# A change to a kernel

A Trainium2 kernel in Tile for eight cores. Each change is traced through the code before it is run; then its result is given, and at the end why.

## The inputs

From the reference program:

~~~python
kernel_name = 'mk_flamingo_gated_d1_seqx_r4_1186a5'
~~~

The reference program's inputs, by name, type and shape, before any split over the cores:

~~~text
x: bfloat16 [32, 256, 256]
ctx_2048: bfloat16 [32, 77, 512]
g_xattn: bfloat16 [1]
g_ffn: bfloat16 [1]
L0_xattn_Wq: bfloat16 [256, 1024]
L0_xattn_Wkv: bfloat16 [512, 2048]
L0_xattn_null_kv: bfloat16 [2, 64]
L0_xattn_Wout: bfloat16 [1024, 256]
L0_xattn_ln_scale: bfloat16 [256]
L0_xattn_ln_bias: bfloat16 [256]
L0_ffn_Wr: bfloat16 [256, 32]
L0_ffn_br: bfloat16 [32]
L0_ffn_Wg_s: bfloat16 [256, 128]
L0_ffn_bg_s: bfloat16 [128]
L0_ffn_Wu_s: bfloat16 [256, 128]
L0_ffn_bu_s: bfloat16 [128]
L0_ffn_Wd_s: bfloat16 [128, 256]
L0_ffn_bd_s: bfloat16 [256]
L0_ffn_Wg: bfloat16 [32, 256, 128]
L0_ffn_bg: bfloat16 [32, 128]
L0_ffn_Wu: bfloat16 [32, 256, 128]
L0_ffn_bu: bfloat16 [32, 128]
L0_ffn_Wd: bfloat16 [32, 128, 256]
L0_ffn_bd: bfloat16 [32, 256]
~~~

## The kernel

This version passes the check below.

~~~python
import concourse.bass as bass
import concourse.tile as tile
from concourse import mybir
from concourse.kernels.custom_comms.mesh import tile_mesh_allgather_device
BF = mybir.dt.bfloat16
F32 = mybir.dt.float32
ALU = mybir.AluOpType
ACTF = mybir.ActivationFunctionType
AX = mybir.AxisListType
def input_shard_spec():
    ax = ("core_a", "core_b", "hbm")
    return {"x": (ax, None, None), "ctx_2048": (ax, None, None)}
def kernel(tc, ins, outs):
    nc = tc.nc
    ins = {k: v[tuple(slice(None) for _ in v.shape)] for k, v in ins.items()}
    out = outs[0][:, :, :]
    NB, J = 4, 78
    with (
        tc.sbuf_pool(name="per", bufs=1) as per,
        tc.sbuf_pool(name="rot", bufs=2) as rot,
        tc.psum_pool(name="ps", bufs=1) as ps,
        tc.tile_pool(name="dr", bufs=1, space=bass.MemoryType.DRAM) as dr,
    ):
        NBUF = {"w": 3, "a": 2, "x": 1, "y0": 1, "y1": 1}
        rings = {"w": [0, ["w"]], "a": [0, ["a", "y0", "a", "y1", "x"]]}
        marks = set()
        def P(ring, shape, dt, name):
            r = rings[ring]
            tag = r[1][r[0] % len(r[1])]
            r[0] += 1
            return ps.tile(shape, dt, tag=tag, bufs=NBUF[tag], name=name)
        def W(shape, dt=F32, name="w"):
            return P("w", shape, dt, name)
        def A(shape, dt=F32, name="a"):
            return P("a", shape, dt, name)
        cx = per.tile([77, 4, 512], BF, tag="cx", name="cx")
        cv = ins["ctx_2048"].rearrange("b m c -> m b c")
        nc.sync.dma_start(out=cx[:, :, 0:256], in_=cv[:, :, 0:256])
        nc.sync.dma_start(out=cx[:, :, 256:512], in_=cv[:, :, 256:512])
        nkt = per.tile([128, 1], BF, name="nkt")
        nkd = ins["L0_xattn_null_kv"].rearrange("t (d o) -> t d o", o=1)
        nc.scalar.dma_start(out=nkt[0:64, :], in_=nkd[0])
        nc.scalar.dma_start(out=nkt[64:128, :], in_=nkd[0])
        xs = per.tile([128, 8, 256], BF, name="xs")
        xv = ins["x"].rearrange("b (s p) d -> p (b s) d", p=128)
        wkv = per.tile([128, 4, 2048], BF, tag="wkv", name="wkv")
        wkv_d = ins["L0_xattn_Wkv"].rearrange("(k p) f -> p k f", p=128)
        nc.sync.dma_start(out=wkv[:, :, 0:256], in_=wkv_d[:, :, 0:256])
        nc.sync.dma_start(out=xs[:, 0:2], in_=xv[:, 0:2])
        nc.sync.dma_start(out=wkv[:, :, 256:512], in_=wkv_d[:, :, 256:512])
        nc.sync.dma_start(out=wkv[:, :, 512:1024], in_=wkv_d[:, :, 512:1024])
        wq = per.tile([128, 2, 1024], BF, name="wq")
        nc.sync.dma_start(out=wq[:], in_=ins["L0_xattn_Wq"].rearrange("(k p) f -> p k f", p=128))
        V = per.tile([J, NB, 16, 65], BF, name="V")
        nc.gpsimd.memset(V[:, :, :, 64:65], 1.0)
        nvd = ins["L0_xattn_null_kv"][1:2, :].unsqueeze(1).to_broadcast([1, 64, 64])
        nc.sync.dma_start(out=wkv[:, :, 1024:1536], in_=wkv_d[:, :, 1024:1536])
        nc.sync.dma_start(out=wkv[:, :, 1536:2048], in_=wkv_d[:, :, 1536:2048])
        nc.sync.dma_start(out=V[77:78, :, :, 0:64].rearrange("p b h d -> p (b h) d"), in_=nvd)
        nc.sync.dma_start(out=xs[:, 2:8], in_=xv[:, 2:8])
        wo = per.tile([128, 8, 256], BF, name="wo")
        nc.sync.dma_start(out=wo[:], in_=ins["L0_xattn_Wout"].rearrange("(k p) f -> p k f", p=128))
        gg = per.tile([128, 2], BF, name="gg")
        nc.sync.dma_start(out=gg[:, 0:1], in_=ins["g_xattn"].unsqueeze(0).to_broadcast([128, 1]))
        nc.sync.dma_start(out=gg[:, 1:2], in_=ins["g_ffn"].unsqueeze(0).to_broadcast([128, 1]))
        lsb = per.tile([128, 2, 256], BF, name="lsb")
        nc.sync.dma_start(out=lsb[:, 0, :], in_=ins["L0_xattn_ln_scale"].unsqueeze(0).to_broadcast([128, 256]))
        nc.sync.dma_start(out=lsb[:, 1, :], in_=ins["L0_xattn_ln_bias"].unsqueeze(0).to_broadcast([128, 256]))
        brb = per.tile([128, 32], BF, name="brb")
        nc.sync.dma_start(out=brb[:], in_=ins["L0_ffn_br"].unsqueeze(0).to_broadcast([128, 32]))
        wr = per.tile([128, 2, 32], BF, name="wr")
        nc.sync.dma_start(out=wr[:], in_=ins["L0_ffn_Wr"].rearrange("(p k) e -> p k e", k=2))
        bias_n = per.tile([66, 128], BF, name="bias_n")
        nc.sync.dma_start(out=bias_n[0:32, :], in_=ins["L0_ffn_bg"])
        nc.sync.dma_start(out=bias_n[32:33, :], in_=ins["L0_ffn_bg_s"].unsqueeze(0))
        nc.sync.dma_start(out=bias_n[33:65, :], in_=ins["L0_ffn_bu"])
        nc.sync.dma_start(out=bias_n[65:66, :], in_=ins["L0_ffn_bu_s"].unsqueeze(0))
        wg = per.tile([128, 33, 2, 128], BF, name="wg")
        wu = per.tile([128, 33, 2, 128], BF, name="wu")
        wd = per.tile([128, 33, 256], BF, name="wd")
        nc.sync.dma_start(out=wg[:, 32], in_=ins["L0_ffn_Wg_s"].rearrange("(p k) i -> p k i", k=2))
        nc.sync.dma_start(out=wu[:, 32], in_=ins["L0_ffn_Wu_s"].rearrange("(p k) i -> p k i", k=2))
        nc.sync.dma_start(out=wd[:, 32], in_=ins["L0_ffn_Wd_s"])
        bda = per.tile([33, 256], BF, name="bda")
        nc.sync.dma_start(out=bda[0:32, :], in_=ins["L0_ffn_bd"])
        nc.sync.dma_start(out=bda[32:33, :], in_=ins["L0_ffn_bd_s"].unsqueeze(0))
        for s in range(0, 32, 8):
            nc.sync.dma_start(out=wg[:, s:s + 8], in_=ins["L0_ffn_Wg"][s:s + 8].rearrange("e (p k) i -> p e k i", k=2))
            nc.sync.dma_start(out=wu[:, s:s + 8], in_=ins["L0_ffn_Wu"][s:s + 8].rearrange("e (p k) i -> p e k i", k=2))
            nc.sync.dma_start(out=wd[:, s:s + 8], in_=ins["L0_ffn_Wd"][s:s + 8].rearrange("e i h -> i e h"))
        zero = per.tile([128, 512], BF, name="zero")
        nc.vector.memset(zero[:], 0.0)
        warm = W([128, 512], name="warm")
        for _ in range(8):
            nc.tensor.matmul(warm[:], lhsT=zero[:, 0:128], rhs=zero[:], start=True, stop=True)
        ident = per.tile([128, 128], BF, name="ident")
        nc.vector.memset(ident[:], 0.0)
        nc.gpsimd.affine_select(out=ident[:], in_=ident[:], compare_op=ALU.not_equal, fill=1.0,
                                base=0, pattern=[[-1, 128]], channel_multiplier=1)
        mhalf = per.tile([128, 2], F32, name="mhalf")
        nc.vector.memset(mhalf[:], -0.5)
        wT = per.tile([33, 1024], BF, name="wT")
        wdram = dr.tile([32, 1024], BF, name="wdram")
        xnT = per.tile([128, 2, 1024], BF, name="xnT")
        x1 = per.tile([128, 8, 256], F32, name="x1")
        cT = per.tile([128, 4, NB * 77], BF, name="cT")
        kT = per.tile([128, 8, NB, J], BF, name="kT")
        sel = per.tile([128, 8, J], BF, name="sel")
        mwide = per.tile([128, 8, 128], BF, name="mwide")
        bgu = per.tile([128, 66], F32, name="bgu")
        bgh = per.tile([128, 33], F32, name="bgh")
        tg = per.tile([128, 2], F32, name="tg")
        ls2 = per.tile([128, 256], F32, name="ls2")
        lb2 = per.tile([128, 256], F32, name="lb2")
        nc.vector.memset(sel[:], 0.0)
        nc.vector.memset(mwide[:], 0.0)
        nc.vector.memset(wT[32:33, :], 1.0)
        def const1():
            for base in (0, -64):
                nc.gpsimd.affine_select(out=sel[:], in_=sel[:], compare_op=ALU.not_equal, fill=-1.0,
                                        base=base, pattern=[[-1, 8], [0, J]], channel_multiplier=1)
        def const2():
            nc.scalar.activation(out=tg[:], in_=gg[:], func=ACTF.Tanh)
            nc.vector.tensor_scalar(out=ls2[:], in0=lsb[:, 0, :], scalar1=tg[:, 0:1], scalar2=None, op0=ALU.mult)
            nc.vector.tensor_scalar(out=lb2[:], in0=lsb[:, 1, :], scalar1=tg[:, 0:1], scalar2=None, op0=ALU.mult)
        def biasT():
            pb = A([128, 66], BF, name="pb")
            nc.tensor.transpose(out=pb[:], in_=bias_n[:], identity=ident[0:66, 0:66])
            nc.vector.tensor_copy(out=bgu[:], in_=pb[:])
            nc.vector.tensor_scalar(out=bgh[:], in0=pb[:, 0:33], scalar1=0.5, scalar2=None, op0=ALU.mult)
        pows = [None]
        def ln_stats(src, n, eps, tag):
            st = rot.tile([128, n, 6], F32, tag=tag + "st", name="st")
            mv = rot.tile([128, n, 2], F32, tag=tag + "mv", name="mv", bufs=4)
            rs = rot.tile([128, n], F32, tag=tag + "rs", name="rs", bufs=4)
            for i, s in enumerate(src):
                nc.vector.bn_stats(out=st[:, i, :], in_=s)
                nc.vector.bn_aggr(out=mv[:, i, :], in_=st[:, i, :])
            nc.gpsimd.tensor_scalar(out=rs[:], in0=mv[:, :, 1], scalar1=float(eps), scalar2=None, op0=ALU.add)
            pows[0] = nc.gpsimd.tensor_tensor(out=rs[:], in0=rs[:], in1=mhalf[:, 0:n], op=ALU.pow)
            return mv, rs
        def ln1_stats(b):
            mv, rs = ln_stats([xs[:, 2 * b + i, :] for i in range(2)], 2, 1e-5, "l1")
            xn = rot.tile([128, 2, 256], BF, tag="xn", name="xn")
            for i in range(2):
                nc.vector.tensor_scalar(out=xn[:, i, :], in0=xs[:, 2 * b + i, :], scalar1=mv[:, i, 0:1],
                                        scalar2=rs[:, i:i + 1], op0=ALU.subtract, op1=ALU.mult)
            xns[b] = xn
        xns = {}
        def ln1(b):
            xn = xns[b]
            pt = A([128, 2, 256], BF, name="pt")
            for i in range(2):
                for k in range(2):
                    nc.tensor.transpose(out=pt[:, k, i * 128:(i + 1) * 128], in_=xn[:, i, k * 128:(k + 1) * 128],
                                        identity=ident[:])
            nc.vector.tensor_copy(out=xnT[:, :, b * 256:(b + 1) * 256], in_=pt[:])
        def ctxT():
            nc.vector.tensor_copy(out=kT[:, :, :, 77], in_=nkt[:].unsqueeze(2).to_broadcast([128, 8, NB]))
            for kk in range(2):
                pc = W([128, 2, NB, 78], BF, name="pc")
                for k in range(2):
                    for b in range(NB):
                        c0 = (2 * kk + k) * 128
                        nc.tensor.transpose(out=pc[:, k, b, 0:77], in_=cx[:, b, c0:c0 + 128], identity=ident[0:77, 0:77])
                nc.scalar.copy(out=cT[:, 2 * kk:2 * kk + 2].rearrange("p k (b j) -> p (k b) j", j=77),
                               in_=pc[:, :, :, 0:77].rearrange("p k b j -> p (k b) j"))
        def kproj(m):
            pk = W([128, NB, 77], name="pk")
            for k in range(4):
                mm = nc.tensor.matmul(pk[:].rearrange("p b j -> p (b j)"), lhsT=wkv[:, k, m * 128:(m + 1) * 128],
                                 rhs=cT[:, k], start=k == 0, stop=k == 3)
            nc.scalar.copy(out=kT[:, m, :, 0:77], in_=pk[:])
            return mm
        def vproj0(hh):
            pv = W([77, 512], name="pv")
            for k in range(4):
                nc.tensor.matmul(pv[:], lhsT=cT[:, k, 0:77], rhs=wkv[:, k, 1024 + hh * 512:1024 + (hh + 1) * 512],
                                 start=k == 0, stop=k == 3)
            nc.scalar.copy(out=V[0:77, 0, hh * 8:(hh + 1) * 8, 0:64], in_=pv[:].rearrange("p (h d) -> p h d", h=8))
        def vproj(c, hh):
            r0, nr = c * 128, (128, 103)[c]
            pv = W([128, 512], name="pv")
            for k in range(4):
                nc.tensor.matmul(pv[0:nr, :], lhsT=cT[:, k, 77 + r0:77 + r0 + nr],
                                 rhs=wkv[:, k, 1024 + hh * 512:1024 + (hh + 1) * 512], start=k == 0, stop=k == 3)
            vs = rot.tile([128, 512], BF, tag="vs", name="vs")
            nc.scalar.copy(out=vs[0:nr, :], in_=pv[0:nr, :])
            for b in range(1, 4):
                lo, hi = max(r0, (b - 1) * 77), min(r0 + nr, b * 77)
                if lo < hi:
                    nc.sync.dma_start(out=V[lo - (b - 1) * 77:hi - (b - 1) * 77, b, hh * 8:(hh + 1) * 8, 0:64],
                                      in_=vs[lo - r0:hi - r0, :].rearrange("p (h d) -> p h d", h=8))
        qTs = {}
        def qproj(b, j):
            if j == 0:
                qTs[b] = rot.tile([128, 8, 256], BF, tag="qT", name="qT", bufs=3)
            pq = A([128, 2, 256], name="pq")
            for i in range(2):
                m = 2 * j + i
                for k in range(2):
                    nc.tensor.matmul(pq[:, i, :], lhsT=wq[:, k, m * 128:(m + 1) * 128],
                                     rhs=xnT[:, k, b * 256:(b + 1) * 256], start=k == 0, stop=k == 1)
            nc.scalar.mul(out=qTs[b][:, 2 * j:2 * j + 2, :], in_=pq[:], mul=0.125)
        def attn(b):
            for j in range(4):
                qproj(b, j)
                yield
            qT = qTs[b]
            mT = rot.tile([128, 256], BF, tag="mT", name="mT")
            for tt in range(2):
                t = 2 * b + tt
                for q in range(2):
                    ss = [A([128, 4, J], name="s%d" % o) for o in range(2)]
                    for i in range(4):
                        p = 4 * q + i
                        for o in range(2):
                            nc.tensor.matmul(ss[o][:, i, :], lhsT=qT[64 * o:64 * o + 64, p, tt * 128:(tt + 1) * 128],
                                             rhs=kT[64 * o:64 * o + 64, p, b, :], start=True, stop=True)
                    for o in range(2):
                        nc.vector.reduce_max(out=mwide[:, t, 64 * o + 4 * q:64 * o + 4 * q + 4], in_=ss[o][:], axis=AX.X)
                    yield
            pm = A([128, 256], BF, name="pm")
            for tt in range(2):
                nc.tensor.transpose(out=pm[:, tt * 128:(tt + 1) * 128], in_=mwide[:, 2 * b + tt, :], identity=ident[:])
            nc.vector.tensor_copy(out=mT[:], in_=pm[:])
            yield
            eT = rot.tile([J, 8, 2, 256], BF, tag="eT", name="eT")
            for q in range(4):
                ss = [A([J, 512], name="sT%d" % o) for o in range(2)]
                for i in range(2):
                    p = 2 * q + i
                    for o in range(2):
                        nc.tensor.matmul(ss[o][:, i * 256:(i + 1) * 256], lhsT=kT[64 * o:64 * o + 64, p, b, :],
                                         rhs=qT[64 * o:64 * o + 64, p, :], start=True, stop=False)
                    for o in range(2):
                        nc.tensor.matmul(ss[o][:, i * 256:(i + 1) * 256], lhsT=sel[64 * o:64 * o + 64, p, :],
                                         rhs=mT[64 * o:64 * o + 64, :], start=False, stop=True)
                for o in range(2):
                    act_chain(nc.scalar.activation, out=eT[:, 2 * q:2 * q + 2, o, :],
                              in_=ss[o][:].rearrange("p (i t) -> p i t", i=2), func=ACTF.Exp)
            marks.add(b)
            yield
            obs = []
            with tc.issue_after(pows[0].ins):
                for t in (2 * b, 2 * b + 1):
                    nc.gpsimd.tensor_tensor(out=x1[:, t, :], in0=xs[:, t, :], in1=lb2[:], op=ALU.add)
            for tt in range(2):
                ob = rot.tile([128, 16, 64], BF, tag="ob", name="ob")
                obs.append(ob)
                for h0, g in ((0, 6), (6, 6), (12, 4)):
                    po = A([128, g, 65], name="po")
                    for i in range(g):
                        h = h0 + i
                        nc.tensor.matmul(po[:, i, :], lhsT=eT[:, h // 2, h % 2, tt * 128:(tt + 1) * 128],
                                         rhs=V[:, b, h, :], start=True, stop=True)
                    rr = rot.tile([128, g], F32, tag="rr%d" % g, name="rr")
                    nc.vector.reciprocal(out=rr[:], in_=po[:, :, 64])
                    nc.vector.tensor_tensor(out=ob[:, h0:h0 + g, :], in0=po[:, :, 0:64],
                                            in1=rr[:].unsqueeze(2).to_broadcast([128, g, 64]), op=ALU.mult)
                    yield
            oTs = []
            for tt in range(2):
                pt = A([128, 8, 128], BF, name="pt2")
                obf = obs[tt][:].rearrange("p h d -> p (h d)")
                for k in range(8):
                    nc.tensor.transpose(out=pt[:, k, :], in_=obf[:, k * 128:(k + 1) * 128], identity=ident[:])
                oT = rot.tile([128, 8, 128], BF, tag="oT", name="oT")
                nc.scalar.copy(out=oT[:], in_=pt[:])
                oTs.append(oT)
                yield
            x2 = rot.tile([128, 2, 256], BF, tag="x2", name="x2")
            for tt in range(2):
                t = 2 * b + tt
                px = A([128, 256], name="px")
                for k in range(8):
                    nc.tensor.matmul(px[:], lhsT=oTs[tt][:, k, :], rhs=wo[:, k, :], start=k == 0, stop=k == 7)
                mv, rs = ln_stats([px[:]], 1, 1e-6, "lo")
                tmp = rot.tile([128, 256], F32, tag="tmp", name="tmp")
                nc.vector.scalar_tensor_tensor(out=tmp[:], in0=px[:], scalar=mv[:, 0, 0:1], in1=ls2[:],
                                               op0=ALU.subtract, op1=ALU.mult)
                nc.vector.scalar_tensor_tensor(out=x1[:, t, :], in0=tmp[:], scalar=rs[:, 0:1], in1=x1[:, t, :],
                                               op0=ALU.mult, op1=ALU.add)
                yield
            mv, rs = ln_stats([x1[:, 2 * b + i, :] for i in range(2)], 2, 1e-5, "l2")
            for tt in range(2):
                t = 2 * b + tt
                nc.vector.tensor_scalar(out=x2[:, tt, :], in0=x1[:, t, :], scalar1=mv[:, tt, 0:1], scalar2=rs[:, tt:tt + 1],
                                        op0=ALU.subtract, op1=ALU.mult)
            yield
            p2 = A([128, 2, 256], BF, name="p2")
            for tt in range(2):
                for k in range(2):
                    nc.tensor.transpose(out=p2[:, k, tt * 128:(tt + 1) * 128], in_=x2[:, tt, k::2], identity=ident[:])
            nc.vector.tensor_copy(out=x2T[:, :, b * 256:(b + 1) * 256], in_=p2[:])
            yield
            pl = A([128, 2, 32], name="pl")
            for tt in range(2):
                t = 2 * b + tt
                for k in range(2):
                    nc.tensor.matmul(pl[:, tt, :], lhsT=x2T[:, k, t * 128:(t + 1) * 128], rhs=wr[:, k, :],
                                     start=k == 0, stop=k == 1)
            lg = rot.tile([128, 2, 32], F32, tag="lg", name="lg")
            nc.vector.tensor_tensor(out=lg[:], in0=pl[:], in1=brb[:].unsqueeze(1).to_broadcast([128, 2, 32]), op=ALU.add)
            af = rot.tile([128, 2, 32], F32, tag="af", name="af")
            nc.scalar.activation(out=lg[:], in_=lg[:], func=ACTF.Tanh, scale=0.5)
            nc.vector.tensor_scalar(out=af[:], in0=lg[:], scalar1=0.5, scalar2=0.5, op0=ALU.mult, op1=ALU.add)
            m8 = rot.tile([128, 2, 8], F32, tag="m8", name="m8")
            rp = rot.tile([128, 2, 32], F32, tag="rp", name="rp")
            sm = rot.tile([128, 2], F32, tag="sm", name="sm")
            for tt in range(2):
                nc.vector.max(out=m8[:, tt, :], in_=af[:, tt, :])
                nc.vector.match_replace(out=rp[:, tt, :], in_to_replace=m8[:, tt, :], in_values=af[:, tt, :], imm_value=0.0)
            nc.vector.reduce_sum(out=sm[:], in_=m8[:], axis=AX.X)
            nc.vector.tensor_scalar(out=sm[:], in0=sm[:], scalar1=1e-9, scalar2=None, op0=ALU.add)
            nc.vector.reciprocal(out=sm[:], in_=sm[:])
            nc.vector.tensor_tensor(out=af[:], in0=af[:], in1=rp[:], op=ALU.subtract)
            wb = rot.tile([128, 2, 32], BF, tag="wb", name="wb")
            nc.vector.tensor_tensor(out=wb[:], in0=af[:], in1=sm[:].unsqueeze(2).to_broadcast([128, 2, 32]), op=ALU.mult)
            yield
            pw = A([32, 256], BF, name="pw")
            for tt in range(2):
                nc.tensor.transpose(out=pw[:, tt * 128:(tt + 1) * 128], in_=wb[:, tt, :], identity=ident[:])
            nc.vector.tensor_copy(out=wT[0:32, b * 256:(b + 1) * 256], in_=pw[:])
            nc.sync.dma_start(out=wdram[:, b * 256:(b + 1) * 256], in_=wT[0:32, b * 256:(b + 1) * 256])
            yield
        last_act = [None]
        def act_chain(f, **kw):
            if last_act[0] is None:
                r = f(**kw)
            else:
                with tc.issue_after(last_act[0]):
                    r = f(**kw)
            last_act[0] = r.ins
        def ffn(b0, nb):
            T, t0, nt = nb * 256, b0 * 256, nb * 2
            ys = [ps.tile([128, 2, 256], F32, tag="y%d" % i, bufs=1, name="y%d" % i) for i in range(nb)]
            order = [32] + list(range(32))
            def down(e, h, first):
                for t in range(nt):
                    nc.tensor.matmul(ys[t // 2][:, t % 2, :], lhsT=h[:, t * 128:(t + 1) * 128], rhs=wd[:, e, :],
                                     start=first and t % 2 == 0, stop=False, skip_group_check=True)
            pend = []
            for n, e in enumerate(order):
                if e < 32 and e % 4 == 0:
                    wbc = rot.tile([128, 4, 512], BF, tag="wbc", name="wbc", bufs=4)
                    nc.sync.dma_start(out=wbc[:, :, 0:T],
                                      in_=wdram[e:e + 4, t0:t0 + T].unsqueeze(0).to_broadcast([128, 4, T]))
                if nb == 1:
                    gu = W([128, 2, 256], name="gu")
                    g, u = gu[:, 0, :], gu[:, 1, :]
                else:
                    g, u = W([128, 512], name="g")[:], W([128, 512], name="u")[:]
                for w_, p_ in ((wg, g), (wu, u)):
                    for k in range(2):
                        nc.tensor.matmul(p_, lhsT=w_[:, e, k, :], rhs=x2T[:, k, t0:t0 + T],
                                         start=k == 0, stop=k == 1)
                gb = rot.tile([128, 512], BF, tag="gb", name="gb", bufs=3)
                h1 = rot.tile([128, 512], BF, tag="h1", name="h1", bufs=4)
                act_chain(nc.scalar.activation, out=gb[:, 0:T], in_=g, func=ACTF.Silu, bias=bgu[:, e:e + 1])
                nc.vector.scalar_tensor_tensor(out=h1[:, 0:T], in0=u, scalar=bgu[:, 33 + e:34 + e], in1=gb[:, 0:T],
                                               op0=ALU.add, op1=ALU.mult)
                if e < 32:
                    h = rot.tile([128, 512], BF, tag="h", name="h", bufs=5)
                    eng = nc.gpsimd if n % 2 == 0 else nc.vector
                    eng.tensor_tensor(out=h[:, 0:T], in0=h1[:, 0:T], in1=wbc[:, e % 4, 0:T], op=ALU.mult)
                else:
                    h = h1
                pend.append((e, h, n == 0))
                if len(pend) > 3:
                    down(*pend.pop(0))
                yield
            for q in pend:
                down(*q)
            for t in range(nt):
                nc.tensor.matmul(ys[t // 2][:, t % 2, :], lhsT=wT[:, t0 + t * 128:t0 + (t + 1) * 128],
                                 rhs=bda[:], start=False, stop=t % 2 == 1, skip_group_check=True)
            of = rot.tile([128, 4, 256], BF, tag="of", name="of")
            for t in range(nt):
                nc.vector.scalar_tensor_tensor(out=of[:, t, :], in0=ys[t // 2][:, t % 2, :], scalar=tg[:, 1:2],
                                               in1=x1[:, 2 * b0 + t, :], op0=ALU.mult, op1=ALU.add)
            ev = per.tile([128, 8, nt * 256], BF, tag="wkv", name="ev")
            tile_mesh_allgather_device(tc, ev[:], of[:, 0:nt].rearrange("p t d -> p (t d)"), "R P F -> S P R F",
                                       replica_groups=[list(range(8))])
            ov = out.rearrange("(r c) (s p) d -> r p c s d", r=8, p=128)
            for r in range(8):
                nc.sync.dma_start(out=ov[r, :, b0:b0 + nb].rearrange("p c s d -> p (c s) d"),
                                  in_=ev[:, r].rearrange("p (t d) -> p t d", t=nt))
            yield
        def ffn_last(b):
            t0 = b * 256
            ys = [ps.tile([128, 256], F32, tag="y%d" % i, bufs=1, name="yl%d" % i) for i in range(2)]
            hs = rot.tile([128, 256], BF, tag="hs", name="hs", bufs=1)
            hk = [rot.tile([128, 16, 256], BF, tag="eT", name="hk") for _ in range(2)]
            order = [32] + list(range(32))
            def hsel(e):
                return hs[:] if e == 32 else hk[e // 16][:, e % 16, :]
            def down(e, t):
                nc.tensor.matmul(ys[t][:], lhsT=hsel(e)[:, t * 128:(t + 1) * 128], rhs=wd[:, e, :],
                                 start=e == 32, stop=False)
            def finish(t):
                nc.tensor.matmul(ys[t][:], lhsT=wT[:, t0 + t * 128:t0 + (t + 1) * 128], rhs=bda[:], start=False, stop=True)
                of = rot.tile([128, 256], BF, tag="ofl", name="ofl")
                nc.vector.scalar_tensor_tensor(out=of[:], in0=ys[t][:], scalar=tg[:, 1:2], in1=x1[:, 2 * b + t, :],
                                               op0=ALU.mult, op1=ALU.add)
                ev = rot.tile([128, 8, 256], BF, tag="qT", name="evl", bufs=3)
                tile_mesh_allgather_device(tc, ev[:], of[:], "R P F -> S P R F", replica_groups=[list(range(8))])
                ov = out.rearrange("(r c) (s p) d -> c s p r d", r=8, p=128)
                for r in range(0, 8, 2):
                    nc.sync.dma_start(out=ov[b, t, :, r:r + 2], in_=ev[:, r:r + 2])
            pend = []
            for n, e in enumerate(order):
                if e < 32 and e % 4 == 0:
                    wbc = rot.tile([128, 4, 512], BF, tag="wbc", name="wbc", bufs=4)
                    nc.sync.dma_start(out=wbc[:, :, 0:256],
                                      in_=wdram[e:e + 4, t0:t0 + 256].unsqueeze(0).to_broadcast([128, 4, 256]))
                gu = W([128, 2, 256], name="gu")
                for i, w_ in enumerate((wg, wu)):
                    for k in range(2):
                        nc.tensor.matmul(gu[:, i, :], lhsT=w_[:, e, k, :], rhs=x2T[:, k, t0:t0 + 256],
                                         start=k == 0, stop=k == 1)
                gb = rot.tile([128, 512], BF, tag="gb", name="gb", bufs=3)
                act_chain(nc.scalar.activation, out=gb[:, 0:256], in_=gu[:, 0, :], func=ACTF.Silu, bias=bgu[:, e:e + 1])
                h1 = hs if e == 32 else rot.tile([128, 512], BF, tag="h1", name="h1", bufs=4)
                nc.vector.scalar_tensor_tensor(out=h1[:, 0:256], in0=gu[:, 1, :], scalar=bgu[:, 33 + e:34 + e],
                                               in1=gb[:, 0:256], op0=ALU.add, op1=ALU.mult)
                if e < 32:
                    eng = nc.gpsimd if e % 2 == 1 and e < 30 else nc.vector
                    eng.tensor_tensor(out=hsel(e), in0=h1[:, 0:256], in1=wbc[:, e % 4, 0:256], op=ALU.mult)
                pend.append(e)
                if len(pend) > 4:
                    down(pend.pop(0), 0)
                yield
            for e in pend:
                down(e, 0)
            finish(0)
            yield
            for e in order:
                down(e, 1)
            finish(1)
            yield
        def seq(*gens):
            for g in gens:
                yield from g
        def call(f, *a):
            f(*a)
            yield
        def merge(a, b, na, nb_):
            live = [a, b]
            while live:
                for g, n in ((a, na), (b, nb_)):
                    if g in live:
                        for _ in range(n):
                            if next(g, "end") == "end":
                                live.remove(g)
                                break
        def hp(g, off):
            while True:
                with tc.high_priority(off):
                    if next(g, "end") == "end":
                        return
                yield
        def zipped(a, b, na, nb_):
            while True:
                for _ in range(na):
                    if next(a, "end") == "end":
                        return
                take(b, nb_)
        def take(g, n):
            for _ in range(n):
                if next(g, "end") == "end":
                    return
        ctxT()
        kproj(0)
        kproj(1)
        ln1_stats(0)
        const1()
        for m in range(2, 8):
            mm = kproj(m)
            if m == 5:
                with tc.issue_after(mm.ins):
                    ln1(0)
        x2T = per.tile([128, 2, 1024], BF, tag="cx", name="x2T")
        a0, a1, a2, a3 = attn(0), attn(1), attn(2), attn(3)
        fill = seq(call(vproj0, 0), call(ln1_stats, 1), call(vproj0, 1), call(const2), call(ln1, 1), call(vproj, 0, 0),
                   call(ln1_stats, 2), call(vproj, 0, 1), call(ln1, 2), call(biasT), call(ln1_stats, 3),
                   call(vproj, 1, 0), call(vproj, 1, 1), call(ln1, 3))
        take(a0, 4)
        r1 = seq(fill, a1)
        zipped(hp(a0, 150), r1, 1, 1)
        while 1 not in marks:
            take(r1, 1)
        rings["a"] = [0, ["a", "a", "x"]]
        rings["w"] = [0, ["w", "w", "w", "y1"]]
        merge(ffn(0, 1), hp(seq(r1, a2), 150), 3, 4)
        rings["a"] = [0, ["a"]]
        rings["w"] = [0, ["w", "w", "w", "x"]]
        f12 = ffn(1, 2)
        zipped(hp(a3, 150), f12, 1, 1)
        take(f12, 99)
        rings["w"] = [0, ["w", "a", "w", "x", "a", "w"]]
        take(ffn_last(3), 99)
~~~

## The check

Each version is built for the chip and then run in the instruction-level simulator with its race detector on. The run must end, and the outputs must be finite and agree with the reference within bounds. A version can fail by a data race, a semaphore race, a deadlock, NaN or inf, wrong values, a read of memory that it has not written, or a refusal by the build. The simulator fills memory that was never written with NaN and refuses most reads of bytes that still belong to an earlier tile. Tile gives a tile its slot at its first write; tiles of one tag take their slots in the order in which the code first writes them, while other ready work may be reordered; a deadlock over slots is found when the kernel is built.

## Change 1, to the kernel above

~~~diff
--- before.py
+++ after.py
@@ -21,6 +21,15 @@
         tc.psum_pool(name="ps", bufs=1) as ps,
         tc.tile_pool(name="dr", bufs=1, space=bass.MemoryType.DRAM) as dr,
     ):
+        pel = [None]
+        def MM(*a, **k):
+            r = nc.tensor.matmul(*a, **k)
+            pel[0] = r.ins
+            return r
+        def TR(**k):
+            r = nc.tensor.transpose(**k)
+            pel[0] = r.ins
+            return r
         NBUF = {"w": 3, "a": 2, "x": 1, "y0": 1, "y1": 1}
         rings = {"w": [0, ["w"]], "a": [0, ["a", "y0", "a", "y1", "x"]]}
         marks = set()
@@ -92,7 +101,7 @@
         nc.vector.memset(zero[:], 0.0)
         warm = W([128, 512], name="warm")
         for _ in range(8):
-            nc.tensor.matmul(warm[:], lhsT=zero[:, 0:128], rhs=zero[:], start=True, stop=True)
+            MM(warm[:], lhsT=zero[:, 0:128], rhs=zero[:], start=True, stop=True)
         ident = per.tile([128, 128], BF, name="ident")
         nc.vector.memset(ident[:], 0.0)
         nc.gpsimd.affine_select(out=ident[:], in_=ident[:], compare_op=ALU.not_equal, fill=1.0,
@@ -125,7 +134,7 @@
             nc.vector.tensor_scalar(out=lb2[:], in0=lsb[:, 1, :], scalar1=tg[:, 0:1], scalar2=None, op0=ALU.mult)
         def biasT():
             pb = A([128, 66], BF, name="pb")
-            nc.tensor.transpose(out=pb[:], in_=bias_n[:], identity=ident[0:66, 0:66])
+            TR(out=pb[:], in_=bias_n[:], identity=ident[0:66, 0:66])
             nc.vector.tensor_copy(out=bgu[:], in_=pb[:])
             nc.vector.tensor_scalar(out=bgh[:], in0=pb[:, 0:33], scalar1=0.5, scalar2=None, op0=ALU.mult)
         pows = [None]
@@ -152,7 +161,7 @@
             pt = A([128, 2, 256], BF, name="pt")
             for i in range(2):
                 for k in range(2):
-                    nc.tensor.transpose(out=pt[:, k, i * 128:(i + 1) * 128], in_=xn[:, i, k * 128:(k + 1) * 128],
+                    TR(out=pt[:, k, i * 128:(i + 1) * 128], in_=xn[:, i, k * 128:(k + 1) * 128],
                                         identity=ident[:])
             nc.vector.tensor_copy(out=xnT[:, :, b * 256:(b + 1) * 256], in_=pt[:])
         def ctxT():
@@ -162,27 +171,27 @@
                 for k in range(2):
                     for b in range(NB):
                         c0 = (2 * kk + k) * 128
-                        nc.tensor.transpose(out=pc[:, k, b, 0:77], in_=cx[:, b, c0:c0 + 128], identity=ident[0:77, 0:77])
+                        TR(out=pc[:, k, b, 0:77], in_=cx[:, b, c0:c0 + 128], identity=ident[0:77, 0:77])
                 nc.scalar.copy(out=cT[:, 2 * kk:2 * kk + 2].rearrange("p k (b j) -> p (k b) j", j=77),
                                in_=pc[:, :, :, 0:77].rearrange("p k b j -> p (k b) j"))
         def kproj(m):
             pk = W([128, NB, 77], name="pk")
             for k in range(4):
-                mm = nc.tensor.matmul(pk[:].rearrange("p b j -> p (b j)"), lhsT=wkv[:, k, m * 128:(m + 1) * 128],
+                mm = MM(pk[:].rearrange("p b j -> p (b j)"), lhsT=wkv[:, k, m * 128:(m + 1) * 128],
                                  rhs=cT[:, k], start=k == 0, stop=k == 3)
             nc.scalar.copy(out=kT[:, m, :, 0:77], in_=pk[:])
             return mm
         def vproj0(hh):
             pv = W([77, 512], name="pv")
             for k in range(4):
-                nc.tensor.matmul(pv[:], lhsT=cT[:, k, 0:77], rhs=wkv[:, k, 1024 + hh * 512:1024 + (hh + 1) * 512],
+                MM(pv[:], lhsT=cT[:, k, 0:77], rhs=wkv[:, k, 1024 + hh * 512:1024 + (hh + 1) * 512],
                                  start=k == 0, stop=k == 3)
             nc.scalar.copy(out=V[0:77, 0, hh * 8:(hh + 1) * 8, 0:64], in_=pv[:].rearrange("p (h d) -> p h d", h=8))
         def vproj(c, hh):
             r0, nr = c * 128, (128, 103)[c]
             pv = W([128, 512], name="pv")
             for k in range(4):
-                nc.tensor.matmul(pv[0:nr, :], lhsT=cT[:, k, 77 + r0:77 + r0 + nr],
+                MM(pv[0:nr, :], lhsT=cT[:, k, 77 + r0:77 + r0 + nr],
                                  rhs=wkv[:, k, 1024 + hh * 512:1024 + (hh + 1) * 512], start=k == 0, stop=k == 3)
             vs = rot.tile([128, 512], BF, tag="vs", name="vs")
             nc.scalar.copy(out=vs[0:nr, :], in_=pv[0:nr, :])
@@ -199,7 +208,7 @@
             for i in range(2):
                 m = 2 * j + i
                 for k in range(2):
-                    nc.tensor.matmul(pq[:, i, :], lhsT=wq[:, k, m * 128:(m + 1) * 128],
+                    MM(pq[:, i, :], lhsT=wq[:, k, m * 128:(m + 1) * 128],
                                      rhs=xnT[:, k, b * 256:(b + 1) * 256], start=k == 0, stop=k == 1)
             nc.scalar.mul(out=qTs[b][:, 2 * j:2 * j + 2, :], in_=pq[:], mul=0.125)
         def attn(b):
@@ -215,14 +224,15 @@
                     for i in range(4):
                         p = 4 * q + i
                         for o in range(2):
-                            nc.tensor.matmul(ss[o][:, i, :], lhsT=qT[64 * o:64 * o + 64, p, tt * 128:(tt + 1) * 128],
+                            MM(ss[o][:, i, :], lhsT=qT[64 * o:64 * o + 64, p, tt * 128:(tt + 1) * 128],
                                              rhs=kT[64 * o:64 * o + 64, p, b, :], start=True, stop=True)
                     for o in range(2):
                         nc.vector.reduce_max(out=mwide[:, t, 64 * o + 4 * q:64 * o + 4 * q + 4], in_=ss[o][:], axis=AX.X)
                     yield
             pm = A([128, 256], BF, name="pm")
-            for tt in range(2):
-                nc.tensor.transpose(out=pm[:, tt * 128:(tt + 1) * 128], in_=mwide[:, 2 * b + tt, :], identity=ident[:])
+            with tc.issue_after(pel[0]):
+                for tt in range(2):
+                    TR(out=pm[:, tt * 128:(tt + 1) * 128], in_=mwide[:, 2 * b + tt, :], identity=ident[:])
             nc.vector.tensor_copy(out=mT[:], in_=pm[:])
             yield
             eT = rot.tile([J, 8, 2, 256], BF, tag="eT", name="eT")
@@ -231,10 +241,10 @@
                 for i in range(2):
                     p = 2 * q + i
                     for o in range(2):
-                        nc.tensor.matmul(ss[o][:, i * 256:(i + 1) * 256], lhsT=kT[64 * o:64 * o + 64, p, b, :],
+                        MM(ss[o][:, i * 256:(i + 1) * 256], lhsT=kT[64 * o:64 * o + 64, p, b, :],
                                          rhs=qT[64 * o:64 * o + 64, p, :], start=True, stop=False)
                     for o in range(2):
-                        nc.tensor.matmul(ss[o][:, i * 256:(i + 1) * 256], lhsT=sel[64 * o:64 * o + 64, p, :],
+                        MM(ss[o][:, i * 256:(i + 1) * 256], lhsT=sel[64 * o:64 * o + 64, p, :],
                                          rhs=mT[64 * o:64 * o + 64, :], start=False, stop=True)
                 for o in range(2):
                     act_chain(nc.scalar.activation, out=eT[:, 2 * q:2 * q + 2, o, :],
@@ -252,7 +262,7 @@
                     po = A([128, g, 65], name="po")
                     for i in range(g):
                         h = h0 + i
-                        nc.tensor.matmul(po[:, i, :], lhsT=eT[:, h // 2, h % 2, tt * 128:(tt + 1) * 128],
+                        MM(po[:, i, :], lhsT=eT[:, h // 2, h % 2, tt * 128:(tt + 1) * 128],
                                          rhs=V[:, b, h, :], start=True, stop=True)
                     rr = rot.tile([128, g], F32, tag="rr%d" % g, name="rr")
                     nc.vector.reciprocal(out=rr[:], in_=po[:, :, 64])
@@ -264,7 +274,7 @@
                 pt = A([128, 8, 128], BF, name="pt2")
                 obf = obs[tt][:].rearrange("p h d -> p (h d)")
                 for k in range(8):
-                    nc.tensor.transpose(out=pt[:, k, :], in_=obf[:, k * 128:(k + 1) * 128], identity=ident[:])
+                    TR(out=pt[:, k, :], in_=obf[:, k * 128:(k + 1) * 128], identity=ident[:])
                 oT = rot.tile([128, 8, 128], BF, tag="oT", name="oT")
                 nc.scalar.copy(out=oT[:], in_=pt[:])
                 oTs.append(oT)
@@ -274,7 +284,7 @@
                 t = 2 * b + tt
                 px = A([128, 256], name="px")
                 for k in range(8):
-                    nc.tensor.matmul(px[:], lhsT=oTs[tt][:, k, :], rhs=wo[:, k, :], start=k == 0, stop=k == 7)
+                    MM(px[:], lhsT=oTs[tt][:, k, :], rhs=wo[:, k, :], start=k == 0, stop=k == 7)
                 mv, rs = ln_stats([px[:]], 1, 1e-6, "lo")
                 tmp = rot.tile([128, 256], F32, tag="tmp", name="tmp")
                 nc.vector.scalar_tensor_tensor(out=tmp[:], in0=px[:], scalar=mv[:, 0, 0:1], in1=ls2[:],
@@ -289,17 +299,19 @@
                                         op0=ALU.subtract, op1=ALU.mult)
             yield
             p2 = A([128, 2, 256], BF, name="p2")
-            for tt in range(2):
-                for k in range(2):
-                    nc.tensor.transpose(out=p2[:, k, tt * 128:(tt + 1) * 128], in_=x2[:, tt, k::2], identity=ident[:])
+            with tc.issue_after(pel[0]):
+                for tt in range(2):
+                    for k in range(2):
+                        TR(out=p2[:, k, tt * 128:(tt + 1) * 128], in_=x2[:, tt, k::2], identity=ident[:])
             nc.vector.tensor_copy(out=x2T[:, :, b * 256:(b + 1) * 256], in_=p2[:])
             yield
             pl = A([128, 2, 32], name="pl")
-            for tt in range(2):
-                t = 2 * b + tt
-                for k in range(2):
-                    nc.tensor.matmul(pl[:, tt, :], lhsT=x2T[:, k, t * 128:(t + 1) * 128], rhs=wr[:, k, :],
-                                     start=k == 0, stop=k == 1)
+            with tc.issue_after(pel[0]):
+                for tt in range(2):
+                    t = 2 * b + tt
+                    for k in range(2):
+                        MM(pl[:, tt, :], lhsT=x2T[:, k, t * 128:(t + 1) * 128], rhs=wr[:, k, :],
+                                         start=k == 0, stop=k == 1)
             lg = rot.tile([128, 2, 32], F32, tag="lg", name="lg")
             nc.vector.tensor_tensor(out=lg[:], in0=pl[:], in1=brb[:].unsqueeze(1).to_broadcast([128, 2, 32]), op=ALU.add)
             af = rot.tile([128, 2, 32], F32, tag="af", name="af")
@@ -319,8 +331,9 @@
             nc.vector.tensor_tensor(out=wb[:], in0=af[:], in1=sm[:].unsqueeze(2).to_broadcast([128, 2, 32]), op=ALU.mult)
             yield
             pw = A([32, 256], BF, name="pw")
-            for tt in range(2):
-                nc.tensor.transpose(out=pw[:, tt * 128:(tt + 1) * 128], in_=wb[:, tt, :], identity=ident[:])
+            with tc.issue_after(pel[0]):
+                for tt in range(2):
+                    TR(out=pw[:, tt * 128:(tt + 1) * 128], in_=wb[:, tt, :], identity=ident[:])
             nc.vector.tensor_copy(out=wT[0:32, b * 256:(b + 1) * 256], in_=pw[:])
             nc.sync.dma_start(out=wdram[:, b * 256:(b + 1) * 256], in_=wT[0:32, b * 256:(b + 1) * 256])
             yield
@@ -338,7 +351,7 @@
             order = [32] + list(range(32))
             def down(e, h, first):
                 for t in range(nt):
-                    nc.tensor.matmul(ys[t // 2][:, t % 2, :], lhsT=h[:, t * 128:(t + 1) * 128], rhs=wd[:, e, :],
+                    MM(ys[t // 2][:, t % 2, :], lhsT=h[:, t * 128:(t + 1) * 128], rhs=wd[:, e, :],
                                      start=first and t % 2 == 0, stop=False, skip_group_check=True)
             pend = []
             for n, e in enumerate(order):
@@ -353,7 +366,7 @@
                     g, u = W([128, 512], name="g")[:], W([128, 512], name="u")[:]
                 for w_, p_ in ((wg, g), (wu, u)):
                     for k in range(2):
-                        nc.tensor.matmul(p_, lhsT=w_[:, e, k, :], rhs=x2T[:, k, t0:t0 + T],
+                        MM(p_, lhsT=w_[:, e, k, :], rhs=x2T[:, k, t0:t0 + T],
                                          start=k == 0, stop=k == 1)
                 gb = rot.tile([128, 512], BF, tag="gb", name="gb", bufs=3)
                 h1 = rot.tile([128, 512], BF, tag="h1", name="h1", bufs=4)
@@ -373,7 +386,7 @@
             for q in pend:
                 down(*q)
             for t in range(nt):
-                nc.tensor.matmul(ys[t // 2][:, t % 2, :], lhsT=wT[:, t0 + t * 128:t0 + (t + 1) * 128],
+                MM(ys[t // 2][:, t % 2, :], lhsT=wT[:, t0 + t * 128:t0 + (t + 1) * 128],
                                  rhs=bda[:], start=False, stop=t % 2 == 1, skip_group_check=True)
             of = rot.tile([128, 4, 256], BF, tag="of", name="of")
             for t in range(nt):
@@ -396,10 +409,10 @@
             def hsel(e):
                 return hs[:] if e == 32 else hk[e // 16][:, e % 16, :]
             def down(e, t):
-                nc.tensor.matmul(ys[t][:], lhsT=hsel(e)[:, t * 128:(t + 1) * 128], rhs=wd[:, e, :],
+                MM(ys[t][:], lhsT=hsel(e)[:, t * 128:(t + 1) * 128], rhs=wd[:, e, :],
                                  start=e == 32, stop=False)
             def finish(t):
-                nc.tensor.matmul(ys[t][:], lhsT=wT[:, t0 + t * 128:t0 + (t + 1) * 128], rhs=bda[:], start=False, stop=True)
+                MM(ys[t][:], lhsT=wT[:, t0 + t * 128:t0 + (t + 1) * 128], rhs=bda[:], start=False, stop=True)
                 of = rot.tile([128, 256], BF, tag="ofl", name="ofl")
                 nc.vector.scalar_tensor_tensor(out=of[:], in0=ys[t][:], scalar=tg[:, 1:2], in1=x1[:, 2 * b + t, :],
                                                op0=ALU.mult, op1=ALU.add)
@@ -417,7 +430,7 @@
                 gu = W([128, 2, 256], name="gu")
                 for i, w_ in enumerate((wg, wu)):
                     for k in range(2):
-                        nc.tensor.matmul(gu[:, i, :], lhsT=w_[:, e, k, :], rhs=x2T[:, k, t0:t0 + 256],
+                        MM(gu[:, i, :], lhsT=w_[:, e, k, :], rhs=x2T[:, k, t0:t0 + 256],
                                          start=k == 0, stop=k == 1)
                 gb = rot.tile([128, 512], BF, tag="gb", name="gb", bufs=3)
                 act_chain(nc.scalar.activation, out=gb[:, 0:256], in_=gu[:, 0, :], func=ACTF.Silu, bias=bgu[:, e:e + 1])
@@ -482,14 +495,32 @@
                     ln1(0)
         x2T = per.tile([128, 2, 1024], BF, tag="cx", name="x2T")
         a0, a1, a2, a3 = attn(0), attn(1), attn(2), attn(3)
-        fill = seq(call(vproj0, 0), call(ln1_stats, 1), call(vproj0, 1), call(const2), call(ln1, 1), call(vproj, 0, 0),
-                   call(ln1_stats, 2), call(vproj, 0, 1), call(ln1, 2), call(biasT), call(ln1_stats, 3),
-                   call(vproj, 1, 0), call(vproj, 1, 1), call(ln1, 3))
         take(a0, 4)
-        r1 = seq(fill, a1)
-        zipped(hp(a0, 150), r1, 1, 1)
+        h0, h1 = hp(a0, 150), a1
+        fill = [call(vproj0, 0), call(vproj0, 1), call(ln1_stats, 1), call(const2), call(ln1, 1), call(vproj, 0, 0),
+                call(vproj, 0, 1)]
+        for f in fill:
+            take(h0, 1)
+            take(f, 1)
+        for _ in range(4):
+            take(h0, 1)
+            take(h1, 1)
+        take(call(biasT), 1)
+        for _ in range(4):
+            take(h0, 1)
+            take(h1, 1)
+        take(call(vproj, 1, 0), 1)
+        take(h0, 1)
+        take(h1, 1)
+        take(call(vproj, 1, 1), 1)
+        r1 = seq(h1, call(ln1_stats, 2), call(ln1, 2), call(ln1_stats, 3), call(ln1, 3))
         while 1 not in marks:
             take(r1, 1)
+        take(h0, 1)
+        take(r1, 1)
+        take(h0, 1)
+        take(r1, 1)
+        take(h0, 9)
         rings["a"] = [0, ["a", "a", "x"]]
         rings["w"] = [0, ["w", "w", "w", "y1"]]
         merge(ffn(0, 1), hp(seq(r1, a2), 150), 3, 4)
~~~

### Trace

1. The diff in order.
 - New `pel`, `MM`, `TR`: wrappers that keep the last traced TensorE instruction; no buffer touched.
 - Warm-up, `biasT`, `ln1`, `ctxT`, `kproj`, `vproj0`, `vproj`, `qproj`, scores, `sT`, `po`, `pt2`, `px`, `ffn`, `ffn_last`: calls renamed to the wrappers, operands unchanged.
 - `pm`, `p2`, `pl`, `pw`: the TensorE calls go inside `with tc.issue_after(pel[0])`.
 - Driver: `fill`, `zipped(hp(a0, 150), r1, 1, 1)` and the old `r1` become an explicit interleave of `h0`, `h1` and list `fill`. `ln1_stats(2)`, `ln1(2)`, `ln1_stats(3)`, `ln1(3)` move behind `a1`. This touches the order in tags `a`, `y0`, `y1`, `x`.

2. The wrappers. `MM(*a, **k)` forwards the positional PSUM operand and keywords; `kproj` returns `mm`, and `mm.ins` is read by the unchanged `with tc.issue_after(mm.ins)`, so `r` must still be returned, and `return r` is there. `TR(**k)` receives only `out=`, `in_=`, `identity=` at each site. Does `.ins` exist on a transpose's result? `r.ins` is read from activation and tensor_tensor results in the old code; the transpose builder is not printed, but the Trainium skill states that a transpose is a matmul with transpose mode on (TensorE page), so a like result is expected. A small residue remains.

3. New names. `h0` and `h1` are now locals of `kernel`. In `attn`, `for h0, g in ((0, 6), ...)` binds its own `h0`; in `ffn`, `h1 = rot.tile(...)` is local, and likewise in `ffn_last`. Loop name `f` collides with nothing, since `call(f, *a)` and `act_chain(f, **kw)` take parameters. No closure reads a changed global name.

4. Segments of `attn`, counted by yields: 1–4 qproj, 5–8 scores, 9 `pm`, 10 exp with `marks.add(b)`, 11–16 `po`, 17–18 `pt2`, 19–20 `px`, 21 `x2`, 22 `p2`, 23 `pl`, 24 `pw`. Total 24.

5. First driver loop, 7 trips, after `take(a0, 4)`. Trip 1: a0 segment 5, `vproj0(0)`. Trip 2: 6, `vproj0(1)`. Trip 3: 7, `ln1_stats(1)`. Trip 4: 8, `const2`. Trip 5: 9, `ln1(1)`. Trip 6: 10, `vproj(0,0)`. Trip 7: 11, `vproj(0,1)`. Does segment 11 read anything unwritten? It reads `V[:, 0, h, :]` for h 0–5, written by `vproj0(0)` in trip 1, row 77 by the early `nvd` DMA, column 64 by the memset. It reads `lb2`, written in trip 4. `pows[0]` was set by `ln1_stats(0)` and again in trip 3, so `.ins` is not taken from None. Every producer precedes its reader in code order, and Tile derives the waits from that.

6. Next loops. Four trips: a0 12–15 with a1 1–4. Segments 14–16 of a0 read the second `eT` half, written in trip 6, and V heads 0–15 of batch 0, written by trip 2. a1's qproj reads `xnT[:, k, 256:512]`, written by `ln1(1)` in trip 5. Then `biasT`. Four trips: a0 16–19 with a1 5–8. Then `vproj(1,0)`, a0 20, a1 9, `vproj(1,1)`. The `while` takes a1 10, which adds mark 1, so it runs once. Then a0 21, a1 11, a0 22, a1 12, and `take(h0, 9)` gives a0 23, 24 and the end. `hp` returns at the end and `take` stops.

7. V for batch 1 at a1 segment 11: `vproj(0, hh)` covers rows 0–127 of the concatenation, so b=1 rows 0–77 are complete, b=2 gets 77–128. `vproj(1, hh)` gives b=2 128–154 and b=3 154–231. All four calls are made before segment 11. The moved calls are complete.

8. `ffn(0, 1)` needs `x2T[:, :, 0:256]`, `wT[0:32, 0:256]`, `wdram` columns 0–256, `bgu`, `tg`, `x1` tiles 0 and 1. All come from a0 22, 24, 19, 20, `biasT`, `const2`, each traced before the merge. `ev` takes tag `wkv`; the last reader of `wkv`, `vproj(1,1)`, is earlier.

9. The deferred layer norms. `seq(r1, a2)` in the merge runs a1 13–24, then `ln1_stats(2)`, `ln1(2)`, `ln1_stats(3)`, `ln1(3)`, then a2. a2's qproj reads `xnT` columns 512–768, written by then; a3 reads 768–1024 after the merge. The merge exhausts both generators, so `ffn(1, 2)` finds batches 1 and 2 finished.

10. Could a slot cycle form? Here that needs a tile whose last accessor is traced at or after the first write of the tile that reuses its slot. PSUM ring tiles are written and read within one segment, and for a0 and a1 the pair `ss` falls on different slots: ring `["a","y0","a","y1","x"]` has adjacent tags distinct, wrap `x`,`a` included; under the later rings `["a", "a", "x"]` and `["a"]`, tag `a` has 2 slots. `xn` with 2 slots: xn0 and xn1 read by `ln1(0)` and `ln1(1)` before xn2. `eT`: a0 and a1 hold both; a2's comes after both finished. `ob`: a1 writes its first at segment 11, a0 read both at 17–18. `x2`, `oT`, `mT` have two slots for a0 and a1. `qT` has three. Nothing reuses forward.

11. Could the new edges close a cycle? In `with tc.issue_after(pel[0])` the argument is evaluated at entry, and is an instruction traced earlier; later updates inside the block do not change it. For `pm` of a0 in trip 5 it is a matmul of `vproj0(1)` in trip 2 or the scores of trip 4, which are later, so the latter. For a0 `pl` at 23 it is the last `TR` of a0 22. The blocks end before `yield`, so no context leaks into another generator. Every edge points backward in trace order, as do the data and slot dependencies of step 10, so the graph stays acyclic. High priority of 150 can only pick among ready instructions.

12. Does a NoSync edge hide a needed wait? The edges join TensorE to TensorE; the wait of `pm` on the `reduce_max` writes, of `p2` on `x2`, of `pl` on the copy into `x2T`, of `pw` on `wb` are separate VectorE dependencies. MATMULs start and complete in program order by the Trainium skill (TensorE page), so the edge itself needs no semaphore.

13. PSUM tags in the merge: `a`, `a`, `x` for A, `w`×3 and `y1` for W, `y0` for `ys`; disjoint as before. ScalarE chain edges via `last_act` stay in trace order: exp a0, exp a1, then Silu.

14. Forecast: no fault found. The riskiest new access is a1 segment 11 reading V after the reshuffle; it is closed by `take(call(vproj, 1, 1), 1)` and the earlier `fill` entries. The unseen return of the transpose builder is the remaining doubt. The version should pass.

Verdict before the run: it passes the check (chance of passing: 88 in 100).

### Result

The version passed the check.

## Why change 1 passed

A near version read memory that it had not written, or went out of bounds:

~~~text
concourse.bass_interp.WorkerFailure: Worker process crashed during simulation: 1 (exit code 1), 2 (exit code 1), 3 (exit code 1), 4 (exit code 1), 5 (exit code 1), 6 (exit code 1), 7 (exit code 1), 8 (exit code 1)
Worker 1 raised RuntimeError: Attempt to read data for sbuf tensor lb2_193 (id: 36) accessed memory that's uninitialized
(The other workers' errors are in this exception's `raised`, and on stderr.)
~~~

From that version to this one:

~~~diff
--- before.py
+++ after.py
@@ -498,6 +498,6 @@
         take(a0, 4)
         h0, h1 = hp(a0, 150), a1
-        fill = [call(vproj0, 0), call(vproj0, 1), call(ln1_stats, 1), call(ln1, 1), call(vproj, 0, 0),
-                call(vproj, 0, 1), call(const2)]
+        fill = [call(vproj0, 0), call(vproj0, 1), call(ln1_stats, 1), call(const2), call(ln1, 1), call(vproj, 0, 0),
+                call(vproj, 0, 1)]
         for f in fill:
             take(h0, 1)
~~~

The change replaces an interleave by `zipped` with a hand-written order, so every producer in `fill` must now be called before its first reader in `h0` or `h1`. The tile that the near version got wrong is `lb2`. Each trip runs `take(h0, 1)` first and `take(f, 1)` second. After `take(a0, 4)`, trip 1 runs segment 5 of `attn(0)` and trip 7 runs segment 11, which adds `in1=lb2[:]` into `x1`. `call(const2)`, the fourth entry of `fill`, writes `lb2` in trip 4.

In the near version `call(const2)` was the seventh entry, so in trip 7 segment 11 was traced first and `const2` second. The message names that read: "sbuf tensor lb2_193 ... accessed memory that's uninitialized". The list of `fill` is all that differs.

The deciding rule is Tile's: dependencies come from the access history. A read traced before the tile's first write gets no wait on that write; the later write only waits for the read. `pows[0]`, `V` for batches 0 and 1, and `xnT` for `attn(1)` are also set before their readers in code order. The new edges name instructions traced earlier, so they add no cycle; the build and the run bear that out. Before this change, `const2` was also fourth, so `lb2` was written in the fourth trip there too.

On a chip. No chip run of this version is shown, and a pass in the simulator leaves that open.

The trace in hindsight. Step 5 decided it: "It reads `lb2`, written in trip 4", three trips before segment 11.

Step 10 is false in "`x2`, `oT`, `mT` have two slots for a0 and a1": `oT` is made once per `tt`, so a0 alone makes two and a1 two more. a0's are read at 19 and 20, before a1's first at 17, which comes in the merge, so no cycle follows.

Step 11 is false in "it is the last `TR` of a0 22": segment 12 of a1 runs between, so `pel[0]` is its last `po` matmul. The edge still points backward.

Step 14 is false in "it is closed by `take(call(vproj, 1, 1), 1)`": as step 7 says, `vproj(1, hh)` writes V only for batches 2 and 3. The projected rows that a1 segment 11 reads, for heads 0–5, come from `vproj(0, 0)` in trip 6, so the read is still covered.

The pass settles the doubt of steps 2 and 14, that a transpose's result has `.ins`.

To carry over. When a Tile driver's interleave is rewritten by hand, number the generator's segments and check that each helper writing a tile (here `const2` for `lb2`) is called before the segment that first reads it, since a read traced first gets no wait on the write.
